# A change to a kernel

A Trainium2 kernel in raw Bass. Each change is traced through the code before it is run; then its result is given, and at the end why.

## The inputs

From the reference program:

~~~python
kernel_name = 'mk_xattn_ffn_d1_seqx_r4_f50d2b'
~~~

The reference program's inputs, by name, type and shape:

~~~text
x: float32 [8, 256, 512]
ctx_2048: float32 [8, 256, 512]
mask_Bx1x2048_fk1: float32 [8, 1, 512]
L0_xattn_Wq: float32 [256, 256]
L0_xattn_bq: float32 [256]
L0_xattn_Wk: float32 [256, 256]
L0_xattn_bk: float32 [256]
L0_xattn_Wv: float32 [256, 256]
L0_xattn_bv: float32 [256]
L0_ffn_gate_w: float32 [8, 512]
L0_ffn_w1: float32 [8, 704, 512]
L0_ffn_w2: float32 [8, 512, 352]
~~~

## The kernel

This version passes the check below. Parts that the changes do not touch are left out, as marked.

~~~python
from contextlib import ExitStack
import numpy as np
import concourse.bass as bass
from concourse import mybir
F32 = mybir.dt.float32
BF16 = mybir.dt.bfloat16
U32 = mybir.dt.uint32
I32 = mybir.dt.int32
ALU = mybir.AluOpType
ACT = mybir.ActivationFunctionType
X = mybir.AxisListType.X
B, C, T = 8, 256, 512
H, D = 16, 16
P = 128
UNITS = B * C // P
UH = P // D
NEG = 1.0e6
SCALE = 1.0 / float(np.sqrt(D))
EPS = 1e-5
E, I = 8, 352
TOKENS = B * C
CAP = TOKENS + P
ROW = T + 2
NT = 52
EARLY = 8
PAIRS = [(0, 0), (0, 1), (0, 2), (1, 0), (1, 1), (2, 0)]
RUNS = [(0, 3, 0), (3, 2, 1), (5, 1, 2)]
BIAS_ROW = D * len(PAIRS)
MAX_ROW = BIAS_ROW + 1
GROUP = 32
RAW_ROWS = BIAS_ROW + 1
ALL_ROWS = MAX_ROW + 3
W1N, W2N = 4 * 2 * I, 3 * T
WN = W1N + W2N
OFFSET, EXPERT, ROWS = range(3)
WRING = 3
ICHUNKS = [(0, 128), (128, 128), (256, 96)]
FIRST, LAST = -5, UNITS + 2
CHUNKS = 6
NPAIR = 16
# ... lines 41 to 47 stand in the diff
NSC = 3
def has(n):
    return 0 <= n < UNITS
def half(n):
    return n % 2
def batch(n):
    return n // 2
def parity(n):
    return (n // 2) % 2
def rows(n):
    return slice(n * P, n * P + P)
class Count:
    def __init__(self, sem, events, step=1):
        self.sem, self.step, self.no = sem, step, {}
        if callable(events):
            events = [(n, name) for n in range(FIRST, LAST + 1) for name in events(n)]
        for event in events:
            self.no[event] = len(self.no) + 1
    def at(self, n, name=None, back=0):
        no = self.no.get((n, name) if name is not None else n)
        return None if no is None or no <= back else (no - back) * self.step
    def total(self):
        return self.step * len(self.no)
FRONT = [[(0, m) for m in range(12, NPAIR)] + [(1, m) for m in range(NPAIR)],
         [(2, m) for m in range(NPAIR)] + [(3, m) for m in range(LEAD)]]
ALL = 2
def pairs_of(n, s):
    at = 3 * s if s < 4 else 2 * s + 4
    return FRONT[n][at:at + (3 if s < 4 else 2)]
def pair_of(n, i):
    m = LEAD + i
    return (n + 1, m) if m < NPAIR else (n + 2, m - NPAIR)
def maxima_of(n, s):
    front = {(0, 1): (0, 1), (0, 4): (1, 0), (1, 1): (1, 1), (1, 6): (2, ALL)}
    return [front[n, s]] if (n, s) in front else []
def heads_of(g):
    return slice(0, UH) if g == ALL else slice(4 * g, 4 * g + 4)
def front_events(n):
    ev = []
    for s in range(8):
        max_ = [(n, ("max", *pair)) for pair in pairs_of(n, s)]
        ev += max_
        if s == VALUES_AT[n]:
            ev.append((n, "v"))
        if s == 3:
            ev.append((n, "q"))
        if n == 0 and s == 0:
            ev.append((-1, "k"))
        if n == 0 and s == 1:
            ev.append((-1, "q"))
        ev += [(n, ("maxT", *part)) for part in maxima_of(n, s)]
        if s == 7:
            ev.append((n, "k"))
    return ev
def tile_events(n):
    if 0 <= n < len(FRONT):
        return front_events(n)
    ahead = {"v": 1, "q": 3, "k": 3, "xT": -2, "logits": -2, "ranks": -2, "maxT": 1}
    ev = []
    for name in STEADY:
        if name == "xT" and n == TAIL:
            ev.append((n, "early"))
        if name == "maxT":
            if has(n + 1):
                ev.append((n, ("maxT", n + 1, ALL)))
        elif name in ahead:
            if has(n + ahead[name]):
                ev.append((n, name))
        elif has(pair_of(n, name)[0]):
            ev.append((n, ("max", *pair_of(n, name))))
    if n == LAST - 1:
        ev.append((n, "count"))
    return ev
FIRST_TILES = ([(-3, "q"), (-3, "k"), (-2, "q"), (-2, "k")] + [(-1, ("max", 0, m)) for m in range(8)]
               + [(-1, "v"), (-1, ("maxT", 0, 0))] + [(-1, ("max", 0, m)) for m in range(8, 12)])
TILES = FIRST_TILES + [tile for n in range(LAST + 1) for tile in tile_events(n)]
MAXIMA = [(n, name[1:]) for n, name in TILES if name[0] == "maxT"]
TILE_NO = {tile: i for i, tile in enumerate(TILES)}
TAIL_NO = TILE_NO[TAIL, "early"]
def slot_no(n, name):
# ... lines 128 to 170 left out
def attention(nc, load_expert, x, ctxt, mask, maskc, maskd, wq, wk, wv, bq, bk, bv, gate, ident, ut, iotas,
# ... lines 172 to 174 left out
    with st:
# ... lines 176 to 227 left out
        before = sb("before", [P, E], BF16)
# ... lines 229 to 286 left out
        drained = Count(sem("tile_drained"), [t for t in TILES if t[1] != "xT"])
        xt_out = Count(sem("xt_out"), of(-2, "xT"))
# ... lines 289 to 356 left out
        def _(sp):
# ... lines 358 to 406 left out
            def load_product(u):
                v = u - 1
                product = pv_d[half(v)].rearrange("g h r t -> (g h) r t")
# ... lines 410 to 413 left out
                sp.dma_start(den[:, :], product[:, D, :].rearrange("h (j t) -> h j t", t=32)
# ... lines 415 to 417 left out
                sp.dma_start(num[:, :], product[:, 0:D, :]).then_inc(post_in.sem, 16)
# ... lines 419 to 429 left out
            def keep_maxima(w, g):
                heads = heads_of(g)
                n = 32 if g == ALL else 16
# ... lines 433 to 439 left out
            def unit(u):
# ... lines 441 to 463 left out
                if u == TAIL:
# ... lines 465 to 482 left out
                if u and has(u + 1):
                    keep_maxima(u + 1, ALL)
# ... lines 485 to 553 left out
        def _(pool):
# ... lines 555 to 559 left out
            def values_out(u):
                w = u + 1
                pool.wait_ge(const_loaded, CONST)
                pool.wait_ge(drained.sem, drained.at(u, "v"))
                if (due := pved.at(u - 1, 7)) is not None:
                    pool.wait_ge(pved.sem, due)
                pool.tensor_tensor(vp[half(w)][:, :, :, 0:D],
                                   vt[:, :, :].rearrange("p c (h d) -> p c h d", d=D),
                                   mc[:, batch(w), :].rearrange("p (c a b) -> p c a b", a=1, b=1)
                                   .broadcast_to([P, 4, UH, D]), ALU.mult).then_inc(vmade.sem, 1)
            def scatter(u):
                v = u - 3
                pool.wait_ge(const_made, MADE)
                pool.wait_ge(ready.sem, ready.at(u - 1, "count" if u == LAST else "ranks"))
# ... lines 574 to 643 left out
            values_out(-1)
# ... lines 645 to 657 left out
            values_out(0)
            part(0, 0)
            batch_rstd(0)
            for u in range(1, UNITS):
# ... lines 662 to 665 left out
                if has(u + 1):
                    values_out(u)
# ... lines 668 to 677 left out
            pool.wait_ge(x1_kept.sem, x1_kept.at(TAIL - 1, "x"))
# ... lines 679 to 696 left out
        def _(act):
# ... lines 698 to 702 left out
            def transposed_out(u):
                act.wait_ge(ready.sem, ready.at(u, "xT"))
                if (due := drained.at(u - 1, "logits")) is not None:
                    act.wait_ge(drained.sem, due)
                nc.scalar.activation(xt[:, :, :], tiles[slot_no(u, "xT")][:, 0, :]
# ... lines 708 to 739 left out
            product_out(TAIL, 1)
# ... lines 741 to 777 left out
        def _(dve):
            def batch_stats(u, step):
                w = u + 5
                if not has(w):
                    return
                at = ln[:, half(w), :]
                if step == 0:
                    dve.wait_ge(x_in[half(w)].sem, x_in[half(w)].at(u, "x"))
                    if (due := normed.at(u - 2, "n")) is not None:
                        dve.wait_ge(normed.sem, due)
                    dve.bn_stats(at[:, 0:6], xin[:, half(w), :]).then_inc(stats.sem, 1)
                if step == 1:
                    dve.wait_ge(stats.sem, stats.at(u, "s"))
                    dve.bn_aggr(at[:, 6:8], at[:, 0:6]).then_inc(stats.sem, 1)
# ... lines 792 to 801 left out
            def token_normalize(u, j):
                v = u - 2
                if not has(v):
                    return
                dve.wait_ge(rstd2.sem, rstd2.at(u, "pow"))
                if j == 0 and (due := routed.at(u - 1, 1)) is not None:
                    dve.wait_ge(routed.sem, due)
                dve.tensor_scalar(xa[:, half(v), j, 0:T], x1[:, half(v), :], l2[:, 6:7], l2[:, 8:9],
                                  ALU.subtract, ALU.mult).then_inc(normed2.sem, 1)
# ... lines 811 to 822 left out
            def reciprocals(u, step):
                if not has(u - 1):
                    return
                if step == 0:
                    dve.wait_ge(den_in.sem, den_in.at(u, "d"))
                    dve.reciprocal(rec[:, 0, :], den[:, :]).then_inc(rec_made.sem, 1)
                if step == 1:
                    dve.wait_ge(rec_made.sem, rec_made.at(u, "r"))
                    if (due := rec_kept.at(u - 1, "k")) is not None:
                        dve.wait_ge(rec_kept.sem, due)
                    dve.tensor_tensor(rec[:, 1, :], rec[:, 0, :], md[:, batch(u - 1), :], ALU.mult
                                      ).then_inc(rec_made.sem, 1)
# ... lines 835 to 837 left out
            def maximum(u, w, j):
                if not has(w):
                    return
                t = tile_of(u, ("max", w, j))
                cols = mx[:, half(w), 2 * j:2 * j + 2]
                if w == 0 and j < 8:
                    at = 4 * (2 - 2 * (j % 2)) + j // 2
                    cols = mx[:, 0, at:at + 5:4]
                dve.tensor_reduce(cols, t[:, :, :], X, ALU.max, negate=True
                                  ).then_inc(drained.sem, 1)
            def split_maxima(u, w, g):
                if not has(w):
                    return
                n = 32 if g == ALL else 16
                t = tile_of(u, ("maxT", w, g))[0:n, 0, 0:P]
                no = MAXIMA.index((u, (w, g)))
                if no:
                    dve.wait_ge(maxrows.sem, maxrows.at(MAXIMA[no - 1][1]))
                dve.tensor_copy(mxt[0:n, 0, :], t).then_inc(maxsplit.sem, 1)
                dve.wait_ge(maxsplit.sem, maxsplit.at((w, g, 0)))
                dve.tensor_tensor(mxr[0:n, :], t, mxt[0:n, 0, :], ALU.subtract).then_inc(drained.sem, 1)
                dve.wait_ge(drained.sem, drained.at(u, ("maxT", w, g)))
                dve.tensor_copy(mxt[0:n, 1, :], mxr[0:n, :]).then_inc(maxsplit.sem, 1)
                dve.wait_ge(maxsplit.sem, maxsplit.at((w, g, 1)))
                dve.tensor_tensor(mxt[0:n, 2, :], mxr[0:n, :], mxt[0:n, 1, :], ALU.subtract
                                  ).then_inc(maxsplit.sem, 1)
            def choose(u, step):
                if not has(u - 2):
                    return
                if step == 0:
                    dve.tensor_copy(lg[:, :], tile_of(u, "logits")[:, 0, 0:E]).then_inc(drained.sem, 1)
                if step == 1:
                    dve.wait_ge(drained.sem, drained.at(u, "logits"))
                    if (due := gate_exp.at(u - 1, "e")) is not None:
                        dve.wait_ge(gate_exp.sem, due)
                    dve.max(v8[:, :], lg[:, :]).then_inc(choice.sem, 1)
                if step == 2:
                    dve.wait_ge(choice.sem, choice.at(u, "v8"))
                    dve.max_index(i8[:, :], v8[:, :], lg[:, :]).then_inc(choice.sem, 1)
                if step == 3:
                    dve.wait_ge(choice.sem, choice.at(u, "i8"))
                    dve.tensor_copy(i8f[:, :], i8[:, :]).then_inc(choice.sem, 1)
                if step == 4:
                    dve.wait_ge(choice.sem, choice.at(u, "i8f"))
                    dve.tensor_tensor(sel[:, :, :], io[:, 8:16].rearrange("p (a e) -> p a e", a=1)
                                      .broadcast_to([P, 2, E]),
                                      i8f[:, 0:2].rearrange("p (j o) -> p j o", o=1).broadcast_to([P, 2, E]),
                                      ALU.is_equal).then_inc(choice.sem, 1)
                if step == 5:
                    dve.wait_ge(choice.sem, choice.at(u, "sel"))
                    if (due := summed.at(u, "s")) is not None:
                        dve.wait_ge(summed.sem, due)
                    dve.tensor_tensor(selb[:, :], sel[:, 0, :], sel[:, 1, :], ALU.add).then_inc(choice.sem, 1)
            def rows_of(u, step):
                v = u - 2
                if not has(v):
                    return
                if step == 0:
                    t = tile_of(u, "ranks")
                    for j in range(2):
                        dve.scalar_tensor_tensor(out=junk[:, j, :], in0=sel[:, j, :], scalar=1.0,
                                                 in1=t[:, 0, 0:E], op0=ALU.mult, op1=ALU.mult,
                                                 accum_out=posf[:, j:j + 1]
                                                 ).then_inc((place, drained)[j].sem, 1)
                if step == 1:
                    dve.wait_ge(place.sem, place.at(u, "p0"))
                    dve.wait_ge(drained.sem, drained.at(u, "ranks"))
                    if (due := routed.at(u - 1, 1)) is not None:
                        dve.wait_ge(routed.sem, due)
                    dve.tensor_copy(pos[:, half(v), :], posf[:, :]).then_inc(place.sem, 1)
            def projection_out(u, side):
                w = u + 3
                if not has(w):
                    return
                t = tile_of(u, "qk"[side])
                dve.wait_ge(ctx_in.sem, ctx_in.at(w - 3 - half(w), "c"))
                if (due := split[side].at(u - 2 + side, 1)) is not None:
                    dve.wait_ge(split[side].sem, due)
                dve.scalar_tensor_tensor(
                    out=qkf[:, half(w), side, :], in0=t[:, 0, :],
                    scalar=bqk[:, side, half(w):half(w) + 1], in1=mb[:, parity(w), :],
                    op0=ALU.add, op1=ALU.mult).then_inc(drained.sem, 1)
            def values_out(u):
                w = u + 1
                if not has(w):
                    return
                t = tile_of(u, "v")
                if (due := vmade.at(u - 1, "v")) is not None:
                    dve.wait_ge(vmade.sem, due)
                dve.tensor_tensor(vt[:, :, :], t[:, 0, :].rearrange("p (c o) -> p c o", c=4),
                                  bv_s[:, half(w) * P:half(w) * P + P].rearrange("p (a o) -> p a o", a=1)
                                  .broadcast_to([P, 4, P]), ALU.add).then_inc(drained.sem, 1)
            def first_unit():
                for m in (12, 13, 14):
                    maximum(0, 0, m)
                projection_out(-1, 1)
                batch_stats(-1, 0)
                batch_stats(-1, 1)
                maximum(0, 0, 15)
                maximum(0, 1, 0)
                maximum(0, 1, 1)
                values_out(0)
                projection_out(-1, 0)
                split_maxima(0, 0, 1)
                for m in (2, 3, 4, 5, 6, 7):
                    maximum(0, 1, m)
                projection_out(0, 0)
                maximum(0, 1, 8)
                maximum(0, 1, 9)
                normalize(-1)
                split_maxima(0, 1, 0)
                maximum(0, 1, 10)
                maximum(0, 1, 11)
                batch_stats(0, 0)
                batch_stats(0, 1)
                for m in (12, 13, 14, 15):
                    maximum(0, 1, m)
                projection_out(0, 1)
            def second_unit():
                for m in (0, 1, 2):
                    maximum(1, 2, m)
                normalize(0)
                values_out(1)
                for m in (3, 4, 5):
                    maximum(1, 2, m)
                split_maxima(1, 1, 1)
                for m in (6, 7, 8, 9):
                    maximum(1, 2, m)
                reciprocals(1, 0)
                maximum(1, 2, 10)
                maximum(1, 2, 11)
                reciprocals(1, 1)
                projection_out(1, 0)
                maximum(1, 2, 12)
                maximum(1, 2, 13)
                maximum(1, 2, 14)
                batch_stats(1, 0)
                maximum(1, 2, 15)
                batch_stats(1, 1)
                maximum(1, 3, 0)
                maximum(1, 3, 1)
                split_maxima(1, 2, ALL)
                maximum(1, 3, 2)
                maximum(1, 3, 3)
                projection_out(1, 1)
            def unit(u):
                maximum(u, *pair_of(u, 0))
                normalize(u - 1)
# ... lines 986 to 1025 stand in the diff
            def do(ins):
                planned[0] += 1
                ins.then_inc(plan_made, 1)
                dve.wait_ge(plan_made, planned[0])
            FULL, NTF, SEG, SEG0, SEG1, T0 = range(6)
            num = io[0:1, 32:32 + NT]
            marks = [ge[:, i, :].rearrange("p (n e) -> p n e", e=E) for i in range(3)]
            CUM = sums[:, 2, E:2 * E]
            def plan_early():
                t = tile_of(TAIL, "early")
                dve.tensor_copy(f[:, T0, :], t[0:1, 0, 0:E]).then_inc(drained.sem, 1)
                dve.wait_ge(drained.sem, drained.at(TAIL, "early"))
                do(dve.tensor_copy(fi[:, 0, :], f[:, T0, :]))
                do(dve.tensor_scalar(fi[:, 1, :], fi[:, 0, :], 7, None, ALU.arith_shift_right))
                do(dve.tensor_copy(f[:, FULL, :], fi[:, 1, :]))
                do(dve.tensor_copy(fulls[:, 1:2], f[:, FULL, 0:1]))
                do(dve.tensor_tensor(fulls[:, 2:3], fulls[:, 1:2], f[:, FULL, 1:2], ALU.add))
                do(dve.tensor_tensor(fulls[:, 3:4], fulls[:, 2:3], f[:, FULL, 2:3], ALU.add))
                do(dve.tensor_scalar(fulls[:, 1:4], fulls[:, 1:4], float(EARLY), None, ALU.min))
                do(dve.tensor_tensor(taken[:, 0:3], fulls[:, 1:4], fulls[:, 0:3], ALU.subtract))
                do(dve.tensor_scalar(f[:, SEG1, 0:2], f[:, FULL, 0:2], -float(P), float(CAP), ALU.mult, ALU.add))
                ne = [1, EARLY, 3]
                g0, g1 = (m[:, 0:EARLY, 0:3] for m in marks[0:2])
                do(dve.tensor_copy(marks[2], num.rearrange("p (n o) -> p n o", o=1).broadcast_to([1, NT, E])))
                do(dve.tensor_tensor(g0, marks[2][:, 0:EARLY, 0:3], fulls[:, 1:4].rearrange("p (o e) -> p o e", o=1)
                                     .broadcast_to(ne), ALU.is_ge))
                do(dve.tensor_tensor(g1, g0, f[0:1, SEG1:SEG1 + 1, 0:3].broadcast_to(ne), ALU.mult))
                do(dve.tensor_reduce(tf[:, 0, 0:EARLY], g0, X, ALU.add))
                do(dve.tensor_reduce(tf[:, 1, 0:EARLY], g1, X, ALU.add))
                do(dve.tensor_scalar(tab[:, OFFSET, 0:EARLY], tf[:, 0, 0:EARLY], float(WRING - 1), float(WN),
                                     ALU.min, ALU.mult))
                do(dve.tensor_scalar(tf[:, 3, :], num, float(P), None, ALU.mult))
                do(dve.tensor_tensor(tf[:, 2, 0:EARLY], tf[:, 3, 0:EARLY], tf[:, 1, 0:EARLY], ALU.add))
                do(dve.tensor_scalar(tab[:, ROWS, 0:EARLY], tf[:, 2, 0:EARLY], float(E * CAP), None, ALU.min))
                do(dve.tensor_scalar(f[:, SEG0, :], taken[:, 1:E + 1], float(P), float(CAP), ALU.mult, ALU.add))
                do(dve.tensor_scalar(marks[2], marks[2], float(EARLY), None, ALU.subtract))
                do(dve.tensor_scalar(tf[:, 4, :], num, taken[:, 0:1], float(EARLY), ALU.add, ALU.subtract))
                do(dve.tensor_scalar(tf[:, 3, :], tf[:, 4, :], float(P), None, ALU.mult))
                assert planned[0] == EARLY_PLANNED
            def plan_rows():
                t = tile_of(LAST - 1, "count")
                dve.tensor_copy(f[:, T0, :], t[0:1, 0, 0:E]).then_inc(drained.sem, 1)
                dve.wait_ge(drained.sem, drained.at(LAST - 1, "count"))
                do(dve.tensor_tensor(f[:, NTF, :], f[:, T0, :], io[0:1, 16:24], ALU.add))
                do(dve.tensor_copy(padrow[:, :], f[:, NTF, :]))
                assert planned[0] == PADS_PLANNED
                do(dve.tensor_scalar(fi[:, 0, :], f[:, T0, :], float(P - 1), None, ALU.add))
                do(dve.tensor_scalar(fi[:, 1, :], fi[:, 0, :], 7, None, ALU.arith_shift_right))
                do(dve.tensor_copy(f[:, NTF, :], fi[:, 1, :]))
                do(dve.tensor_tensor(sums[:, 0, E:2 * E], f[:, NTF, :], taken[:, 0:E], ALU.subtract))
                do(dve.tensor_tensor(sums[:, 1, E:2 * E], sums[:, 0, E:2 * E], sums[:, 0, E - 1:2 * E - 1], ALU.add))
                do(dve.tensor_tensor(sums[:, 0, E:2 * E], sums[:, 1, E:2 * E], sums[:, 1, E - 2:2 * E - 2], ALU.add))
                do(dve.tensor_tensor(CUM, sums[:, 0, E:2 * E], sums[:, 0, E - 4:2 * E - 4], ALU.add))
                do(dve.scalar_tensor_tensor(out=f[:, SEG, :], in0=f[:, NTF, :], scalar=-float(P), in1=f[:, SEG0, :],
                                            op0=ALU.mult, op1=ALU.add))
                ne = [1, NT, E]
                do(dve.tensor_tensor(marks[0], marks[2], sums[:, 2:3, E:2 * E].broadcast_to(ne), ALU.is_ge))
                do(dve.tensor_tensor(marks[1], marks[0], f[0:1, SEG:SEG + 1, :].broadcast_to(ne), ALU.mult))
                do(dve.tensor_reduce(tf[:, 1, :], marks[1], X, ALU.add))
                do(dve.tensor_tensor(tab[:, ROWS, EARLY:], tf[:, 3, EARLY:], tf[:, 1, EARLY:], ALU.add))
                do(dve.tensor_reduce(tf[:, 0, :], marks[0], X, ALU.add))
                do(dve.tensor_scalar(tf[:, 2, :], tf[:, 0, :], float(E - 1), None, ALU.min))
                do(dve.tensor_copy(tab[:, EXPERT, :], tf[:, 2, :]))
                assert planned[0] == ROWS_PLANNED
            def plan_experts():
                do(dve.tensor_copy(ends[:, :], CUM))
                do(dve.tensor_scalar(tf[:, 4, :], tf[:, 2, :], float(WRING), float(-WRING), ALU.is_ge, ALU.mult))
                do(dve.tensor_scalar(tf[:, 5, :], tf[:, 2, :], float(2 * WRING), float(-WRING), ALU.is_ge, ALU.mult))
                do(dve.tensor_tensor(tf[:, 6, :], tf[:, 4, :], tf[:, 5, :], ALU.add))
                do(dve.tensor_tensor(tf[:, 7, :], tf[:, 6, :], tf[:, 2, :], ALU.add))
                do(dve.tensor_scalar(tab[:, OFFSET, EARLY:], tf[:, 7, EARLY:], float(WN), None, ALU.mult))
                do(dve.tensor_scalar(f[:, T0, 0:1], sums[:, 2, 2 * E - 1:2 * E], float(EARLY + 1), None, ALU.add))
                do(dve.tensor_copy(pairi[:, 0:1], f[:, T0, 0:1]))
                do(dve.tensor_scalar(pairi[:, 1:2], pairi[:, 0:1], 1, None, ALU.arith_shift_right))
                do(dve.tensor_scalar(pairi[:, 2:3], pairi[:, 1:2], 2.0, 1.0, ALU.mult, ALU.subtract))
                assert planned[0] == ALL_PLANNED
            def fetch(n, k):
                dve.wait_ge(xt_ready, n + 1)
                if later(n, 2):
                    dve.wait_ge(up_done, n - 1)
                    dve.wait_ge(noted, (n - 1) * 2)
                dve.tensor_copy(xtl[k], xtp.rearrange("p (c o) -> p c o", c=4)).then_inc(copied, 1)
                dve.tensor_copy(meta[:, k, :], xl[:, k, T:T + 2]).then_inc(xt_made, 1)
# ... lines 1109 to 1132 left out
            def tile(n, k):
                finish(n - 1, 1 - k)
                fetch(n + 1, 1 - k)
# ... lines 1136 to 1159 left out
            for u in (-5, -4):
                batch_stats(u, 0)
                batch_stats(u, 1)
# ... lines 1163 to 1173 left out
            projection_out(-3, 0)
            dve.wait_ge(wk_in, 32)
            projection_out(-3, 1)
# ... lines 1177 to 1180 left out
            projection_out(-2, 0)
            projection_out(-2, 1)
# ... lines 1183 to 1189 left out
            values_out(-1)
            split_maxima(-1, 0, 0)
            for j in range(8, 12):
                maximum(-1, 0, j)
            for u in (-3, -2):
                batch_stats(u, 0)
                batch_stats(u, 1)
# ... lines 1197 to 1204 left out
            fetch(1, 1)
            token_normalize(UNITS, 0)
            token_normalize(UNITS, 1)
# ... lines 1208 to 1210 left out
            fetch(2, 0)
            reciprocals(UNITS, 0)
            reciprocals(UNITS, 1)
# ... lines 1214 to 1217 left out
            fetch(3, 1)
            for step in range(6):
                choose(UNITS, step)
# ... lines 1221 to 1223 left out
            rows_of(UNITS, 0)
            rows_of(UNITS, 1)
            finish(2, 0)
            fetch(4, 0)
# ... lines 1228 to 1232 left out
            token_normalize(UNITS + 1, 0)
            token_normalize(UNITS + 1, 1)
            finish(3, 1)
            fetch(5, 1)
# ... lines 1237 to 1239 left out
            for step in range(6):
                choose(UNITS + 1, step)
            rows_of(UNITS + 1, 0)
            rows_of(UNITS + 1, 1)
            finish(4, 0)
            fetch(6, 0)
# ... lines 1246 to 1250 left out
            fetch(7, 1)
# ... lines 1252 to 1262 left out
        def _(pe):
            def slot(u, name):
# ... lines 1265 to 1268 left out
                for last in (TILES[b] for b in back if b >= 0):
                    if last[1] == "xT":
# ... lines 1271 to 1274 left out
            def scores(u, s, j):
                g, c = s // 4, s % 4
                h = 4 * g + j
                if u == 0 and c == 0 and j == 0:
                    pe.wait_ge(stacked[g].sem, stacked[g].at(g - 2, "g"))
                if s == 0 and j == 0:
                    pe.wait_ge(maxrows.sem, maxrows.at((u, 0 if u < 2 else ALL)))
                if u < 2 and s == 4 and j == 0:
                    pe.wait_ge(maxrows.sem, maxrows.at((u, 1)))
                if (due := exped.at(u, (s, j), back=NSC)) is not None:
                    pe.wait_ge(exped.sem, due)
                nc.tensor.matmul(sc[(32 * u + 4 * s + j) % NSC][:, :],
                                 ks[half(u)][0:ALL_ROWS, h, c * P:c * P + P],
                                 qs[half(u)][0:ALL_ROWS, h, :], start=True, stop=True
                                 ).then_inc(scored.sem, 1)
# ... lines 1290 to 1306 left out
            def product(u, s):
                g, c = s // 4, s % 4
                if s == 0:
                    pe.wait_ge(vmade.sem, vmade.at(u - 1, "v"))
                    if (due := pv_out.at(u - 1, 1)) is not None:
                        pe.wait_ge(pv_out.sem, due)
                if s == 4:
                    pe.wait_ge(pv_out.sem, pv_out.at(u, 0))
                pe.wait_ge(exped.sem, exped.at(u, (s, 3)))
                for i in range(4):
                    last = nc.tensor.matmul(pvb[32 * i:32 * i + 32, :], vp[half(u)][:, c, 4 * g + i, :],
                                            pr[(8 * u + s) % NPR][:, i, :], start=(c == 0), stop=(c == 3))
                last.then_inc(pved.sem, 1)
            def project(u, side):
                w = u + 3
                if not has(w):
                    return
                t = slot(u, "qk"[side])
                if side == 0:
                    pe.wait_ge(normed.sem, normed.at(w - 4 - half(w), "n"))
                else:
                    pe.wait_ge(ctx_in.sem, ctx_in.at(w - 3 - half(w), "c"))
                weight, source = ((wq_s, xh), (wk_s, cin))[side]
                for c in range(2):
                    last = nc.tensor.matmul(t[:, 0, :], weight[:, c, half(w) * P:half(w) * P + P],
                                            source[:, parity(w), c, :], start=(c == 0), stop=(c == 1))
                last.then_inc(ready.sem, 1)
# ... lines 1334 to 1345 left out
            def transpose_tokens(u):
# ... lines 1347 to 1349 left out
                t = slot(u, "xT")
# ... lines 1351 to 1354 left out
            def logits(u):
                if not has(u - 2):
                    return
                pe.wait_ge(xt_out.sem, xt_out.at(u, "xT"))
                t = slot(u, "logits")
# ... lines 1360 to 1363 left out
            def ranks(u):
                if not has(u - 2):
                    return
                pe.wait_ge(choice.sem, choice.at(u, "selb"))
                t = slot(u, "ranks")
                if (due := summed.at(u, "s")) is not None:
                    pe.wait_ge(summed.sem, due)
                nc.tensor.matmul(t[:, 0, 0:E], ones[0:1, :], first[:, :], start=True, stop=False)
                nc.tensor.matmul(t[:, 0, 0:E], upper[:, :], selb[:, :], start=False, stop=False)
                nc.tensor.matmul(t[:, 0, 0:E], ones[:, :], before[:, :], start=False, stop=True
                                 ).then_inc(ready.sem, 1)
            def count_early():
                pe.wait_ge(summed.sem, summed.at(TAIL, "s"))
                t = slot(TAIL, "early")
                nc.tensor.matmul(t[:, 0, 0:E], ones[:, :], before[:, :], start=True, stop=True).then_inc(ready.sem, 1)
# ... lines 1379 to 1381 left out
                nc.tensor.matmul(t[:, 0, 0:E], ones[:, :], selb[:, :], start=False, stop=True).then_inc(ready.sem, 1)
            def transpose_maxima(u, w, g):
                last = 7 if g == 0 else NPAIR - 1
                pe.wait_ge(drained.sem, max(drained.at(n, ("max", w, last)) or 0 for n in (u - 1, u)))
                t = slot(u, ("maxT", w, g))
                n, at = (32, 0) if g == ALL else (16, 16 * g)
                nc.tensor.transpose(t[0:n, 0, 0:P], mx[:, half(w), at:at + n], idf[:, :]).then_inc(ready.sem, 1)
            def transpose_rows(n, k):
                pe.wait_ge(xl_in[k], ((n - k) // 2 + 1) * 16)
                if later(n, 1):
                    pe.wait_ge(xt_made, n)
                for c in range(4):
                    last = nc.tensor.transpose(xtp[:, c * P:c * P + P], xl[:, k, c * P:c * P + P], idf[:, :])
                last.then_inc(xt_ready, 1)
            def expand(k, off, dst, o, done):
                for c in range(4):
                    last = nc.tensor.matmul(dst[:, 0:I], xtl[k][:, c, :],
                                            wring[:, bass.ds(off + (c * 2 * I + o), I)],
                                            start=(c == 0), stop=(c == 3))
                last.then_inc(done, 1)
            def transpose_act(n, k):
                pe.wait_ge(act_done, n + 1)
                if later(n, 1):
                    pe.wait_ge(at_made, n)
                for c, (o, w) in enumerate(ICHUNKS):
                    last = nc.tensor.transpose(atp[0:w, c * P:c * P + P], ac[:, k, o:o + w], idf[:, :])
                last.then_inc(at_ready, 1)
            def down(n, k):
                off = entry(pe, OFFSET, n, (WRING - 1) * WN)
                pe.wait_ge(at_made, n + 1)
                if later(n, 1):
                    pe.wait_ge(y_made, n)
                for c, (o, w) in enumerate(ICHUNKS):
                    last = nc.tensor.matmul(dp, acT[0:w, c, :], wring[0:w, bass.ds(off + (W1N + c * T), T)],
                                            start=(c == 0), stop=(c == len(ICHUNKS) - 1))
                last.then_inc(down_done, 1)
            def raw(u, i):
                w, m = pair_of(u, i)
                if has(w):
                    raw_scores(u, w, m)
            def front(u):
                for s in range(8):
                    todo = pairs_of(u, s)
                    scores(u, s, 0)
                    scores(u, s, 1)
                    scores(u, s, 2)
                    for w, m in todo[:1]:
                        raw_scores(u, w, m)
                    scores(u, s, 3)
                    if s == 0 and u:
                        product(u - 1, 7)
                    if s:
                        product(u, s - 1)
                    for w, m in todo[1:]:
                        raw_scores(u, w, m)
                    if s == VALUES_AT[u]:
                        values(u)
                    if u == 0 and s == 0:
                        project(-1, 1)
                    if u == 0 and s == 1:
                        project(-1, 0)
                    if s == 3:
                        project(u, 0)
                    for w, g in maxima_of(u, s):
                        transpose_maxima(u, w, g)
                    if s == 7:
                        project(u, 1)
            def unit(u):
                scores(u, 0, 0)
                scores(u, 0, 1)
                scores(u, 0, 2)
                raw(u, 0)
                scores(u, 0, 3)
                if u > len(FRONT):
                    product(u - 1, 6)
                product(u - 1, 7)
                raw(u, 1)
                scores(u, 1, 0)
                raw(u, 2)
                scores(u, 1, 1)
                scores(u, 1, 2)
# ... lines 1463 to 1520 stand in the diff
            pe.wait_ge(wk_in, 32)
            project(-3, 1)
            project(-2, 0)
            project(-2, 1)
            pe.wait_ge(qf_in, 5 * 16)
            for m in range(8):
                first_raw(-1, m)
            pe.wait_ge(const_loaded, CONST)
            values(-1)
            pe.wait_ge(const_made, MADE)
            pe.wait_ge(ones_made, 4)
            transpose_maxima(-1, 0, 0)
            for m in range(8, 12):
                raw_scores(-1, 0, m)
            pe.sem_inc(down_done, 1)
            for u in range(len(FRONT)):
                front(u)
            for u in range(len(FRONT), UNITS):
                unit(u)
            def gate(n, k):
                off = entry(pe, OFFSET, n, (WRING - 1) * WN)
                if later(n, EARLY):
                    expert = entry(pe, EXPERT, n, E - 1)
                    pe.wait_ge(experts_in, expert + 1)
                pe.wait_ge(xt_made, n + 1)
                if later(n, 2):
                    pe.wait_ge(act_done, n - 1)
                expand(k, off, gp[k], 0, gate_done)
                return off
            def tile(n, k):
                off = gate(n, k)
                transpose_act(n - 1, 1 - k)
                transpose_rows(n + 1, 1 - k)
                expand(k, off, up[k], I, up_done)
                down(n - 1, 1 - k)
            for e in range(WRING):
                pe.wait_ge(weights_in[e], 16 * CHUNKS)
            off = gate(0, 0)
            product(TAIL, 6)
            product(TAIL, 7)
            transpose_rows(1, 1)
            expand(0, off, up[0], I, up_done)
            off = gate(1, 1)
            transpose_act(0, 0)
            transpose_rows(2, 0)
            expand(1, off, up[1], I, up_done)
            pe.wait_ge(pv_out.sem, pv_out.total())
            down(0, 0)
            transpose_tokens(UNITS)
            off = gate(2, 0)
            transpose_act(1, 1)
            transpose_rows(3, 1)
            logits(UNITS)
            expand(0, off, up[0], I, up_done)
            down(1, 1)
            off = gate(3, 1)
            ranks(UNITS)
            transpose_act(2, 0)
            transpose_rows(4, 0)
            expand(1, off, up[1], I, up_done)
            down(2, 0)
            off = gate(4, 0)
            transpose_act(3, 1)
            transpose_rows(5, 1)
            transpose_tokens(UNITS + 1)
            expand(0, off, up[0], I, up_done)
            down(3, 1)
            logits(UNITS + 1)
            off = gate(5, 1)
            ranks(UNITS + 1)
            count_all()
            transpose_act(4, 0)
            transpose_rows(6, 0)
            expand(1, off, up[1], I, up_done)
            down(4, 0)
            tile(6, 0)
            tile(7, 1)
            pe.wait_ge(plan_made, ALL_PLANNED)
            count = pairs(pe)
            other_tiles(pe, tile, count)
# ... lines 1601 to 1641 left out
~~~

## The check

Each version is built for the chip and then run in the instruction-level simulator with its race detector on. The run must end, and the outputs must be finite and agree with the reference within bounds. A version can fail by a data race, a semaphore race, a deadlock, NaN or inf, wrong values, a read of memory that it has not written, or a refusal by the build. The simulator fills memory that was never written with NaN and refuses most reads of bytes that still belong to an earlier tile.

## Change 1, to the kernel above

~~~diff
--- before.py
+++ after.py
@@ -41,7 +41,7 @@
 LEAD = 4
 VALUES_AT = 1, 0
 NPR = 3
-STEADY = (0, 1, 2, "v", 3, 4, 5, 6, "q", 7, "xT", 8, 9, 10, "logits", 11, 12, 13, "maxT", "k", "ranks", 14, 15)
+STEADY = (0, 1, 2, "v", 3, 4, 5, 6, "q", "xT", 7, 8, 9, 10, "logits", 11, "k", "maxT", "ranks", 12, 13, 14, 15)
 NSLOT = 2
 TAIL = UNITS - 1
 EARLY_PLANNED, PADS_PLANNED, ROWS_PLANNED, ALL_PLANNED = 22, 24, 39, 49
@@ -986,40 +986,40 @@
                 maximum(u, *pair_of(u, 1))
                 maximum(u, *pair_of(u, 2))
                 token_stats(u, 0)
+                values_out(u)
                 token_stats(u, 1)
-                values_out(u)
-                maximum(u, *pair_of(u, 3))
-                token_normalize(u, 0)
-                maximum(u, *pair_of(u, 4))
-                maximum(u, *pair_of(u, 5))
-                token_normalize(u, 1)
                 if u == TAIL:
                     plan_early()
+                maximum(u, *pair_of(u, 3))
+                maximum(u, *pair_of(u, 4))
+                token_normalize(u, 0)
+                maximum(u, *pair_of(u, 5))
+                reciprocals(u, 0)
+                reciprocals(u, 1)
                 maximum(u, *pair_of(u, 6))
-                reciprocals(u, 0)
+                token_normalize(u, 1)
                 projection_out(u, 0)
+                batch_stats(u, 0)
+                batch_stats(u, 1)
                 maximum(u, *pair_of(u, 7))
                 maximum(u, *pair_of(u, 8))
-                batch_stats(u, 0)
                 maximum(u, *pair_of(u, 9))
-                batch_stats(u, 1)
                 maximum(u, *pair_of(u, 10))
-                reciprocals(u, 1)
                 choose(u, 0)
                 choose(u, 1)
+                choose(u, 2)
+                choose(u, 3)
                 maximum(u, *pair_of(u, 11))
+                choose(u, 4)
+                projection_out(u, 1)
+                choose(u, 5)
+                split_maxima(u, u + 1, ALL)
+                rows_of(u, 0)
+                rows_of(u, 1)
+                if u == TAIL:
+                    fetch(0, 0)
                 maximum(u, *pair_of(u, 12))
                 maximum(u, *pair_of(u, 13))
-                choose(u, 2)
-                split_maxima(u, u + 1, ALL)
-                choose(u, 3)
-                choose(u, 4)
-                choose(u, 5)
-                if u == TAIL:
-                    fetch(0, 0)
-                projection_out(u, 1)
-                rows_of(u, 0)
-                rows_of(u, 1)
                 maximum(u, *pair_of(u, 14))
                 maximum(u, *pair_of(u, 15))
             planned = [0]
@@ -1463,58 +1463,57 @@
                 scores(u, 1, 3)
                 values(u)
                 scores(u, 2, 0)
+                scores(u, 2, 1)
                 raw(u, 3)
-                scores(u, 2, 1)
                 scores(u, 2, 2)
+                scores(u, 2, 3)
                 raw(u, 4)
-                scores(u, 2, 3)
-                scores(u, 3, 0)
-                raw(u, 5)
-                scores(u, 3, 1)
                 product(u, 0)
                 product(u, 1)
-                raw(u, 6)
-                project(u, 0)
-                scores(u, 3, 2)
-                raw(u, 7)
-                scores(u, 3, 3)
-                scores(u, 4, 0)
-                scores(u, 4, 1)
                 if u == TAIL:
                     count_early()
+                raw(u, 5)
+                scores(u, 3, 0)
+                raw(u, 6)
+                scores(u, 3, 1)
+                scores(u, 3, 2)
+                scores(u, 3, 3)
+                project(u, 0)
+                scores(u, 4, 0)
                 transpose_tokens(u)
+                scores(u, 4, 1)
                 scores(u, 4, 2)
+                raw(u, 7)
+                scores(u, 4, 3)
                 raw(u, 8)
-                scores(u, 4, 3)
-                raw(u, 9)
                 product(u, 2)
                 product(u, 3)
+                raw(u, 9)
                 scores(u, 5, 0)
-                raw(u, 10)
                 scores(u, 5, 1)
                 scores(u, 5, 2)
+                raw(u, 10)
+                scores(u, 5, 3)
                 logits(u)
-                scores(u, 5, 3)
+                scores(u, 6, 0)
+                scores(u, 6, 1)
                 raw(u, 11)
+                project(u, 1)
+                scores(u, 6, 2)
+                if has(u + 1):
+                    transpose_maxima(u, u + 1, ALL)
+                product(u, 4)
+                product(u, 5)
+                ranks(u)
+                raw(u, 12)
+                scores(u, 6, 3)
+                raw(u, 13)
                 if u == TAIL:
                     transpose_rows(0, 0)
-                scores(u, 6, 0)
-                raw(u, 12)
-                scores(u, 6, 1)
-                scores(u, 6, 2)
-                scores(u, 6, 3)
-                raw(u, 13)
-                product(u, 4)
-                product(u, 5)
-                if has(u + 1):
-                    transpose_maxima(u, u + 1, ALL)
                 scores(u, 7, 0)
-                project(u, 1)
+                raw(u, 14)
                 scores(u, 7, 1)
                 scores(u, 7, 2)
-                scores(u, 7, 3)
-                ranks(u)
-                raw(u, 14)
                 raw(u, 15)
             pe.wait_ge(wq_in, 32)
             project(-3, 0)
~~~

### Trace

1. The hunks, in order.
- `STEADY`: "xT" moves before 7; "k", "maxT" and "ranks" move before 12. It touches `TILES`, the slot numbers (`NSLOT = 2`) and the counts of `ready` and `drained`.
- DVE `unit(u)`: `values_out`, `plan_early`, `token_normalize`, `reciprocals`, `batch_stats`, `choose`, `projection_out(u, 1)`, `rows_of`, `split_maxima` and `fetch(0, 0)` move. It touches `vt`, `rec`, `l2`, `lg`, `sel`, `mxt`, `posf`.
- PE `unit(u)`: `scores`, `raw`, `product`, `project`, the transposes, `logits`, `ranks` and `count_early` move. It touches the `sc` banks, the tile slots, `scored`, `pved`. The header goes from 58 to 57 lines.

2. Tile order. New PE order: 0,1,2,v,3,4,(early),5,6,q,xT,7,8,9,10,logits,11,k,maxT,ranks,12–15. New `STEADY` gives the same order for every tile except "early". DVE drains 0,1,2,v,(early),3,4,5,6,q,7..10,logits,11,k,maxT,ranks,12–15, which also matches with xT excluded from `drained`. For u = 2..6 no "early" exists, so this closes there.

3. "early" at u = 7. `if name == "xT" and n == TAIL: ev.append((n, "early"))` numbers it after q. DVE now calls `plan_early()` before `maximum(u, *pair_of(u, 3))`. Does its wait hold? At TAIL, `pair_of(7, i)` names unit 8 for i up to 11 and unit 9 above, and `elif has(pair_of(n, name)[0])` drops those events. "v" wants unit 8, "q" and "k" unit 10: all dropped. So TAIL's tiles are early, xT, logits, ranks only. Nothing stands before early but the previous unit's tiles, so `drained.at(TAIL, "early")` is met by the copy itself. The suspicion closes; the early place is legal in order.

4. Maxima transpose. `transpose_maxima(u, u + 1, ALL)` needs the maximum of (u+1, 15), which is i = 11 (`m = LEAD + i`). DVE runs `maximum(u, *pair_of(u, 11))` before `split_maxima`, and PE has `raw(u, 11)` before the transpose. Closed by `pe.wait_ge(drained.sem, ...)`.

5. Ranks. PE `ranks(u)` waits `choice.at(u, "selb")`, made by `choose(u, 5)`. Before it DVE needs the k tile (`project(u, 1)` is ahead on PE) and logits (also ahead). `split_maxima` follows and its transpose is ahead of `ranks`. No cycle among these lines. `rows_of(u, 0)` reads `sel` after `choose(u, 5)` waited for it.

6. Reciprocals. Step 0 waits `den_in`, step 1 waits `rec_made.at(u, "r")`, so the adjacent pair is ordered; the old pair was ordered by the same wait. The product of u-1 is finished on PE near the top of the unit. The SP order is partly left out.

7. Scores count. Each unit should issue 32: (s, j) for s 0..7, j 0..3. Listing the new unit: s = 0, 1 and 2 complete; 3: 0,1,2,3; 4: 0,1,2,3; 5: 0,1,2,3; 6: 0,1,2,3; 7: `scores(u, 7, 0)`, `scores(u, 7, 1)`, `scores(u, 7, 2)`. The line `scores(u, 7, 3)` is removed and no plus line restores it. Each unit from 2 issues 31 increments of `scored`.

8. Consequence. The bank index `(32 * u + 4 * s + j) % NSC` and `exped.at(u, (s, j), back=NSC)` still count 32 per unit. `product(u, s)` waits `exped.at(u, (s, 3))`, so ACT's exponential for (7, 3) is still expected. The ACT body is left out; `exped` is numbered by (s, j), and its exponentials must await scores.
- Unit 2 ends with `scored` at 95, not 96. In unit 3, score number 97 waits `exped` 94, which is met, and raises `scored` to 96. ACT then exponentiates bank 95 % 3 = 2, holding score (2, 7, 0) again: a stale finite value. `product(2, 7)` comes after four scores of unit 3, so it goes on.
- Unit 3 ends at 126 of 128. Score number 129 needs `exped` 126, met by `scored` 126.
- Unit 4 ends at 157 of 160: its last, number 159, needs `exped` 156 with `scored` at 156, met. Number 161 in unit 5 waits `exped` 158, which needs `scored` 158, while only 157 exist. PE is blocked in order and ACT waits for PE.

9. Could a race come earlier? With the shortfall at 1 or 2, ACT's wait for number k is met by a later score, so its read is after the true write, and PE's overwrite waits for `exped`. `scored` is raised by PE alone; the Trainium skill on TensorE states that matmuls complete in program order. No race follows.

10. Weighing. Stale values arise at the end of unit 2, but the run never reaches an output comparison: PE and ACT stop for ever at the start of unit 5, on every schedule. Even apart from the bank waits, the totals of `scored` fall short by six. The forecast is a deadlock.

Verdict before the run: it deadlocks (chance of passing: 2 in 100).

### Result

The version deadlocked.

~~~text
DeadlockException: Deadlock detected!
simulate(): machine quiescent with 46 timeline(s) still parked — deadlock:
  core 0 I-1411: parked on SemWait { wait: SyncWait { sync_type: semaphore, id: 178, ant_name: Some("stats2"), wait_mode: sem_ge_imm, wait_value: Some(8), wait_reg: None }, receive_overhead_ns: 35 }
  core 0 I-2548: parked on SemWait { wait: SyncWait { sync_type: semaphore, id: 150, ant_name: Some("scored"), wait_mode: sem_ge_imm, wait_value: Some(158), wait_reg: None }, receive_overhead_ns: 8 }
  core 0 I-347: parked on SemWait { wait: SyncWait { sync_type: semaphore, id: 150, ant_name: Some("scored"), wait_mode: sem_ge_imm, wait_value: Some(160), wait_reg: None }, receive_overhead_ns: 0 }
  core 0 I-4334: parked on SemWait { wait: SyncWait { sync_type: semaphore, id: 147, ant_name: Some("tile_ready"), wait_mode: sem_ge_imm, wait_value: Some(140), wait_reg: None }, receive_overhead_ns: 7 }
  core 0 I-6732: parked on SemWait { wait: SyncWait { sync_type: semaphore, id: 151, ant_name: Some("exped"), wait_mode: sem_ge_imm, wait_value: Some(158), wait_reg: None }, receive_overhead_ns: 29 }
[cut]
~~~

## Trying a fix

Steps 7 and 8 found it: `scores(u, 7, 3)` was removed and never put back. The timelines parked on `scored` 158 and `exped` 158 match the arithmetic there, with 157 scores issued through unit 4. The missing call belongs after `scores(u, 7, 2)`, where `exped` counts it.

~~~diff
--- before.py
+++ after.py
@@ -1515,4 +1515,5 @@
                 scores(u, 7, 1)
                 scores(u, 7, 2)
+                scores(u, 7, 3)
                 raw(u, 15)
             pe.wait_ge(wq_in, 32)
~~~

Each steady unit again issues 32 scores in the order of the bank index, so `scored` and `exped` agree. Score (7, 3) waits for the exponential of (7, 0), whose ring place `product(u, 4)` has already freed, and the tile order is untouched. The remaining risk is a second deadlock or race that this one hid: the earlier `reciprocals` and `plan_early` lean on SP, Pool and ACT lines left out. The printed waits look sound. Chance of passing: 83 in 100.

The patched version passed the check.

The pass confirms that the missing score was the fault and that no second fault lay behind it in the simulator; the patched version was not run on a chip. The patch cures the fault, adds no wait beyond the one on `exped` that the restored `scores` call makes itself, and keeps every other move of the change. The forecast's `product(u, 4)` freeing a ring place for ACT's exponentials rests on left-out ACT lines.

## Why change 1 failed

The deciding rule comes from the code: consumers numbered for 32 scores per unit need 32 increments, and a ring of `NSC` = 3 stops once the shortfall has reached 3. Before the change, `scores(u, 7, 3)` stood ahead of `ranks(u)` and kept that count.

A chip would also be harmed: the Trainium skill on debugging hangs lists unsatisfiable semaphore waits as a cause of kernel hangs. Not run on hardware.

The trace in hindsight. The verdict before the run was right, and the real cause was reached. Step 7 decided it by counting three scores for s = 7, and step 8 carried the loss to the two waits that can never be met.

Some statements were false. Steps 2, 3 and 10 take the kernel to have 8 units, but `UNITS = B * C // P` is 2048 // 128 = 16, so `TAIL` is 15, not 7. In step 3, `pair_of(15, i)` names units 16 and 17, "v" wants 16, and "q" and "k" want 18; those tiles are still dropped, so its conclusion holds. In step 10 the steady units are 2 to 15, so the totals of `scored` would fall short by fourteen, not six. Step 10 also says "Stale values arise at the end of unit 2". `scored` is then 95, so exponential 96 becomes ready only after the first score of unit 3 raises it to 96, as step 8 itself says.

Step 8 rested on the left-out ACT body for the exponential's wait; the parked wait for `scored` 158 supports that inference. Step 9's finding of no race rests on the same unseen body; the message names none. Step 6 left the SP order open. The patched version keeps the moved `reciprocals` lines and passed, so that order held in the simulator.

To carry over. When an unrolled producer schedule is reordered by hand, list every (s, j) call per unit and compare the total with the 32 that the ring index and the semaphore numbering assume. If it falls short at all, the last waits on the count cannot be met; the ring stops earlier, where the shortfall added up over the units reaches its depth.
